# A change to a kernel

A Trainium2 kernel in raw Bass for eight cores. Each change is traced through the code before it is run; then its result is given, and at the end why.

## The inputs

From the reference program:

~~~python
kernel_name = 'mk_adaln_d1_jaxref_2048_691d61'
~~~

The reference program's inputs, by name, type and shape, before any split over the cores:

~~~text
L0_attn_x: float32 [4, 2048, 2048]
L0_attn_Wq: float32 [2048, 2048]
L0_attn_Wk: float32 [2048, 2048]
L0_attn_Wv: float32 [2048, 2048]
L0_attn_Wg: float32 [2048, 48]
L0_attn_Wo: float32 [2048, 2048]
L0_ffn_w_gating: float32 [2, 2048, 8192]
L0_ffn_w_linear: float32 [8192, 2048]
L0_c: float32 [4, 2048]
L0_wmod: float32 [2048, 12288]
~~~

## The kernel

This version passes the check below. Parts that the changes do not touch are left out, as marked.

~~~python
import numpy as np
import ml_dtypes
import concourse.bass as bass
import concourse.mybir as mybir
from concourse.bass_utils import run_bass_kernel_spmd
F32 = mybir.dt.float32
BF16 = mybir.dt.bfloat16
U8 = mybir.dt.uint8
ALU = mybir.AluOpType
AF = mybir.ActivationFunctionType
AX = mybir.AxisListType
BF = ml_dtypes.bfloat16
H, HD, D, NT, OT = 16, 128, 2048, 2048, 1024
NDC = 16
NHC = 64
KAPPA = float(HD) ** -0.5
INVIS = -2097152.0
THR_MIN = -1048576.0
CUR = 4194304.0
KEYOFF = -32768.0
EPS = 1e-5
def _blocks(s):
    own = [2 * j + s for j in range(8)]
    oth = [2 * j for j in range(8)] if s == 1 else [15] + [2 * j - 1 for j in range(1, 8)]
    return own, oth
def _perm_ids(s):
    own, oth = _blocks(s)
    return np.concatenate([np.arange(b * 128, b * 128 + 128) for b in own + oth])
def _consts_for_parity(s):
# ... lines 30 to 35 left out
    c["cosk"] = np.tile(ck, (2, 1)).astype(BF)
# ... lines 37 to 49 left out
    cu = np.zeros((OT, 32), np.float32)
    cu[np.arange(OT), np.arange(OT) // 64] = CUR
    c["curadd"] = np.ascontiguousarray(
        cu.reshape(8, 128, 32).transpose(1, 0, 2).reshape(128, 256)).astype(BF)
# ... lines 54 to 57 left out
    Z = np.zeros((128, 128), np.float32)
    first = np.concatenate([B1, B2 if s == 1 else Z, B1, B2], 1)
    gen = np.concatenate([B1, B2, B1, B2], 1)
    c["swam"] = np.concatenate([first, gen], 1).astype(BF)
    c["tri"] = (KEYOFF * (tk > tq).astype(np.float32)).astype(BF)
    return c
MOD_ORDER = [x for dc in range(16) for x in (16 + dc, dc)] + list(range(32, 96))
def _stage(ins):
    x = np.asarray(ins["L0_attn_x"], dtype=np.float32)
    def f32(n):
        return np.asarray(ins[n], np.float32)
    qkv = np.stack([f32("L0_attn_W" + n).reshape(16, 128, 16, 128) for n in "qkv"])
    wm = f32("L0_wmod").reshape(16, 128, 96, 128)[:, :, MOD_ORDER, :]
    shared = {
# ... lines 72 to 74 left out
        "wg": np.ascontiguousarray(f32("L0_attn_Wg").reshape(16, 128, 48).transpose(1, 0, 2)),
        "wu": np.ascontiguousarray(
            f32("L0_ffn_w_gating").reshape(2, 16, 128, 64, 128).transpose(3, 2, 0, 1, 4)),
        "wl": np.ascontiguousarray(
# ... lines 79 to 83 left out
    for core in range(8):
# ... lines 85 to 89 left out
        m["xoT"] = np.ascontiguousarray(
            x[b][perm[:OT]].T.reshape(16, 128, OT).transpose(1, 0, 2))
        m["cT"] = np.ascontiguousarray(f32("L0_c")[b].reshape(16, 128).T)
        maps.append(m)
    return maps
def _slots():
    out = []
    for g in range(2):
# ... lines 98 to 110 left out
        if g == 1:
            for o in (0, 8):
                for c in range(4):
                    out.append(("D", g, [(o + c, 0, 512, 0)]))
    return out
SLOTS = _slots()
NSL = len(SLOTS)
LAST_OF_G = {max(i for i, s in enumerate(SLOTS) if s[1] == g): g for g in range(2)}
WSEQ = {p: k for k, p in enumerate(i for i, s in enumerate(SLOTS) if s[0] == "W")}
PV_AT = {}
for _p, _s in enumerate(SLOTS):
    PV_AT.setdefault(_p + (3 if _s[0] == "W" else 2), []).append(_p)
G_END = {g: p + 2 for p, g in LAST_OF_G.items()}
N_MM = {"Q": 16, "K": 16, "V": 64}
COST = {"Q": 1.0, "K": 1.0, "V": 0.26}
def _long_tiles(h):
    n = h + 1
    if n == H:
        return []
    return [("Q", n, 0), ("Q", n, 1), ("K", n, 0), ("K", n, 1), ("K", n, 2), ("K", n, 3),
            ("V", n, 0), ("V", n, 1), ("V", n, 2), ("V", n, 3)]
def _small_at(h):
    n = h + 1
    at = {1: [("VC", h, 0)], 11: [("OT", h, 0)]}
    if h < 13:
        at[8] = [("MG", h, 0)]
        at[18] = [("MG", h, 1)]
    if h >= 1:
        at[5] = [("OT", h - 1, 1)]
    if n < H:
        at[16] = [("SC", n, 0)]
        at[20] = [("T", n, 0)]
        at[21] = [("T", n, 1)]
    return at
MG_OF = [("MG", c // 5, 0 if c % 5 < 3 else 1) for c in range(64)]
MG_BLOCKS = {t: [c for c in range(64) if MG_OF[c] == t] for t in MG_OF}
def _pace(h):
    tiles = _long_tiles(h)
    costs = [COST[t[0]] for t in tiles for _ in range(N_MM[t[0]])]
    ends = [int(x) for x in np.cumsum([N_MM[t[0]] for t in tiles])]
    total = sum(costs)
    counts, done_at, i, acc = [], {}, 0, 0.0
    for p in range(NSL):
        n0 = i
        while i < len(costs) and (acc < total * (p + 1) / NSL - 1e-6 or p == NSL - 1):
            acc += costs[i]
            i += 1
        counts.append(i - n0)
        done_at[p] = [t for t, en in zip(tiles, ends) if n0 < en <= i]
    return counts, done_at
PACE = [_pace(h) for h in range(H)]
SMALL = [_small_at(h) for h in range(H)]
START_TILES = [("Q", 0, 0), ("Q", 0, 1), ("K", 0, 0), ("K", 0, 1), ("K", 0, 2), ("K", 0, 3),
               ("V", 0, 0), ("V", 0, 1), ("GT", 0, 0), ("V", 0, 2), ("V", 0, 3),
               ("SC", 0, 0), ("T", 0, 0), ("T", 0, 1)]
PE_ORDER = list(START_TILES)
for _h in range(H):
    for _p in range(NSL):
        PE_ORDER.append(("S", _h, _p))
        PE_ORDER += SMALL[_h].get(_p, [])
        PE_ORDER += PACE[_h][1][_p]
PE_ORDER.append(("OT", H - 1, 1))
F_TILES = [t for t in PE_ORDER if t[0] != "S"]
F_NO = {t: i for i, t in enumerate(F_TILES)}
ACT_KINDS = ("Q", "K", "VC", "OT", "T", "GT", "SC")
DVE_KINDS = ("V", "MG", "SC")
ACT_NO, DVE_NO = {}, {}
for _t in F_TILES:
    if _t[0] in ACT_KINDS:
        ACT_NO[_t] = len(ACT_NO) + 1
    if _t[0] in DVE_KINDS:
        DVE_NO[_t] = len(DVE_NO) + 1
START_BANK = {("K", 0, 0): 0, ("K", 0, 1): 1, ("K", 0, 2): 2, ("K", 0, 3): 3,
              ("Q", 0, 0): 4, ("Q", 0, 1): 5}
F_BANK, F_BEFORE = {}, {}
_kf, _ks, _held = 0, 0, {}
for _t in PE_ORDER:
    if _t in START_BANK:
        F_BANK[_t] = START_BANK[_t]
    elif _t[0] in ("Q", "K", "V"):
        F_BANK[_t] = 6 + _kf % 2
        _kf += 1
    else:
        F_BANK[_t] = 4 + _ks % 2
        _ks += 1
    F_BEFORE[_t] = _held.get(F_BANK[_t])
    _held[F_BANK[_t]] = _t
def _rope_pos(h):
    at = {}
    for p in range(NSL):
        for t in PACE[h][1][p]:
            if t[0] in "QK" and t[2] % 2 == 1:
                at.setdefault(min(p + 2, NSL - 1), []).append(
                    0 if t[0] == "Q" else 1 + t[2] // 2)
    return at
WO_EARLY, WO_FROM = 6, 12
WO_COUNT = [0 if p < WO_FROM else WO_EARLY * 16 * (p - WO_FROM + 1) // (NSL - WO_FROM)
            - WO_EARLY * 16 * (p - WO_FROM) // (NSL - WO_FROM) for p in range(NSL)]
_cum = [sum(WO_COUNT[:p + 1]) for p in range(NSL)]
WO_DONE = {p: [u for u in range(WO_EARLY) if (_cum[p - 1] if p else 0) < 16 * (u + 1) <= _cum[p]]
           for p in range(NSL)}
WO_BANK = [6 + u % 2 if u < 8 else (6, 7, 4, 5)[u % 4] for u in range(32)]
WO_PRIOR = [max([v for v in range(u) if WO_BANK[v] == WO_BANK[u]], default=None) for u in range(32)]
STAT_AT = {}
_v = 0
for _u in range(8, 32):
    STAT_AT[_u] = []
    for _ in range(2):
        if _v <= _u - 2:
            STAT_AT[_u].append(_v)
            _v += 1
STAT_AT[32] = list(range(_v, 32))
UP_ORDER = [(hc, hf) for hf in range(2) for hc in range(3)] + \
           [(hc, hf) for hc in range(3, NHC) for hf in range(2)]
UP_NO = {u: k for k, u in enumerate(UP_ORDER)}
MOD_SLOT = [i % 8 for i in range(32)] + [i % 4 for i in range(64)]
MOD_AFTER = {3: 0, 6: 1, 9: 2, 12: 3, 15: 4}
MOD_VAL, MOD_PRIOR = [], []
_cnt, _lastin = {}, {}
for _i, _s in enumerate(MOD_SLOT):
    _cnt[_s] = _cnt.get(_s, 0) + 16
    MOD_VAL.append(_cnt[_s])
    MOD_PRIOR.append(_lastin.get(_s))
    _lastin[_s] = _i
def build_nc():
    nc = bass.Bass("TRN2", target_bir_lowering=False)
    def din(name, shape, dt=F32):
        return nc.dram_tensor(name, list(shape), dt, kind="ExternalInput").ap()
    xtok = din("xtok", (NT, D))
    xoT = din("xoT", (128, NDC, OT))
    wqkv = din("wqkv", (H, 128, 3, NDC, 128))
    wo = din("wo", (NDC, 128, NDC, 128))
    wg = din("wg", (128, NDC, 48))
    wu = din("wu", (NHC, 128, 2, NDC, 128))
    wl = din("wl", (NDC, 128, NHC, 128))
    wmod = din("wmod", (96, 128, NDC, 128))
    cT = din("cT", (128, 16))
# ... lines 248 to 251 left out
    am_c = din("ameans", (128, 256), BF16)
    cmpadd_c = din("cmpadd", (128, 256), BF16)
    curadd_c = din("curadd", (128, 256), BF16)
    swam_c = din("swam", (128, 1024), BF16)
    tri_c = din("tri", (128, 128), BF16)
    outT = nc.dram_tensor("outT", [D, OT], F32, kind="ExternalOutput").ap()
    x2_dr = nc.dram_tensor("x2_dr", [128, NDC, OT], F32, kind="Internal").ap()
    sem = nc.alloc_semaphore
    c0_ld, c1_ld, wg_ld = sem("c0_ld"), sem("c1_ld"), sem("wg_ld")
    x_ld = [sem(f"x_ld{i}") for i in range(4)]
    wm_ld = [sem(f"wm_ld{i}") for i in range(8)]
    w_ld = [sem(f"w_ld{i}") for i in range(2)]
    sw_ld = [sem(f"sw_ld{i}") for i in range(2)]
    wo_ld = [sem(f"wo_ld{i}") for i in range(NDC)]
    xo_ld = [sem(f"xo_ld{i}") for i in range(NDC)]
    wu_ld = [sem(f"wu_ld{i}") for i in range(3)]
    wl_ld = [sem(f"wl_ld{i}") for i in range(8)]
    x2r_ld = [sem(f"x2r_ld{i}") for i in range(2)]
    out_st = [sem(f"out_st{i}") for i in range(2)]
    x2_st = sem("x2_st")
    silu_e, silu_rdy = sem("silu_e"), sem("silu_rdy")
    dve_ln, st_rdy, act_ln, rs_rdy, nm_rdy = (
        sem("dve_ln"), sem("st_rdy"), sem("act_ln"), sem("rs_rdy"), sem("nm_rdy"))
    xn_rdy, xt_full, xt_evA, xt_evV = sem("xn_rdy"), sem("xt_full"), sem("xt_evA"), sem("xt_evV")
    gm_done, mod_ev, hsc_rdy, gate_e, gate_rdy = (
        sem("gm_done"), sem("mod_ev"), sem("hsc_rdy"), sem("gate_e"), sem("gate_rdy"))
    init_rdy = sem("init_rdy")
    f_full, f_evA, f_evV = sem("f_full"), sem("f_evA"), sem("f_evV")
    s_full, p_rdy, pw_rdy, p_used = sem("s_full"), sem("p_rdy"), sem("pw_rdy"), sem("p_used")
    o_done, cmp_rdy, cmb, cmb_k = sem("o_done"), sem("cmp_rdy"), sem("cmb"), sem("cmb_k")
    rope_mul, rope_done, kc_rdy = sem("rope_mul"), sem("rope_done"), sem("kc_rdy")
    pc_rdy, rank_k, tin_rdy = sem("pc_rdy"), sem("rank_k"), sem("tin_rdy")
    wo_ps, x2_rdy, x2b_rdy, sq_rdy, sq_free = (
        sem("wo_ps"), sem("x2_rdy"), sem("x2b_rdy"), sem("sq_rdy"), sem("sq_free"))
    mod2_k, mod2_rdy, var_k, var_rdy, ln2_a, rstd_rdy, mr_rdy = (
        sem("mod2_k"), sem("mod2_rdy"), sem("var_k"), sem("var_rdy"), sem("ln2_a"),
        sem("rstd_rdy"), sem("mr_rdy"))
    t1_k, t2_rdy, h2_rdy = sem("t1_k"), sem("t2_rdy"), sem("h2_rdy")
    up_ps, gel_rdy, act_rdy = sem("up_ps"), sem("gel_rdy"), sem("act_rdy")
    dn_ps, wl_used, res_rdy = sem("dn_ps"), sem("wl_used"), sem("res_rdy")
    AMAX = 210688
    arena = nc.alloc_sbuf_tensor("ARENA", [128, AMAX], U8)
    PS = nc.alloc_psum_tensor("PS", [128, 8, 512], F32)
    def V_(off, shape, dt):
        per = int(np.prod(shape[1:])) * mybir.dt.size(dt)
        assert off % 32 == 0 and off + per <= AMAX, (off, per)
        ap = arena[0:shape[0], off:off + per].bitcast(dt)
        if len(shape) > 2:
            names = [f"d{i}" for i in range(1, len(shape))]
            ap = ap.rearrange("p (" + " ".join(names) + ") -> p " + " ".join(names),
                              **{n: shape[i + 1] for i, n in enumerate(names)})
        return ap
    A, B, C, DD = 0, 65536, 131072, 163840
    hT = V_(A, [128, NDC, NT], BF16)
    wqkv_sb = V_(B, [128, 2, 3, NDC, 128], BF16)
    K_sb = V_(B + 24576, [128, 2, NT], BF16)
    Q_sb = V_(B + 32768, [128, 2, OT], BF16)
    V_sb = V_(B + 36864, [128, 2, 16, 130], BF16)
    T_sb = V_(B + 45184, [128, 2, OT], BF16)
    raw = V_(B + 49280, [128, 2, 1024], BF16)
    swp = V_(B + 53376, [128, 2, 1024], BF16)
    P_sb = V_(B + 57472, [128, 4, 512], BF16)
    Tin = V_(B + 61568, [128, 8, 128], BF16)
    oT = V_(C, [128, 2, H, 512], BF16)
    cos = V_(DD, [128, NT], BF16)
    sin = V_(DD + 4096, [128, NT], BF16)
    eexp = V_(DD + 8192, [128, NT], BF16)
    ident = V_(DD + 12288, [128, 128], BF16)
    tri = V_(DD + 12544, [128, 128], BF16)
    am = V_(DD + 12800, [128, 256], BF16)
    curadd = V_(DD + 13312, [128, 256], BF16)
    cmpadd = V_(DD + 13824, [128, 256], BF16)
    swam = V_(DD + 14336, [128, 2, 512], BF16)
    SC0 = DD + 32768
    gates = V_(SC0, [128, 8, 48], F32)
    wg_sb = V_(SC0 + 1536, [128, NDC, 48], BF16)
# ... lines 328 to 339 left out
    SM = SC0 + 12800
# ... lines 341 to 345 left out
    silu = V_(SM + 672, [128, 16], BF16)
    mv = V_(SM + 704, [128, 16, 2], F32)
    rstd1 = V_(SM + 832, [128, 16], F32)
    nmr = V_(SM + 896, [128, 16], F32)
    clsc = V_(SM + 960, [128, 48], F32)
    x_sb = V_(C, [128, 4, D], F32)
    bnst = V_(SC0 + 10496, [128, 4, 4, 6], F32)
    XN_OFF = [B + 12288, B + 16384, B + 20480, B + 57472]
    xn = [V_(o, [128, D], BF16) for o in XN_OFF]
    WM_OFF = [DD + 16384 + 4096 * i for i in range(4)] + [B + 45184, B + 28672, B + 49280, B + 53376]
    wm_sb = [V_(o, [128, NDC, 128], BF16) for o in WM_OFF]
    wo_sb = [V_(DD + 16384 + 4096 * dc if dc < 4 else A + 4096 * dc, [128, NDC, 128], BF16)
             for dc in range(NDC)]
    x2 = V_(B, [128, NDC, OT], F32)
    h2 = V_(C, [128, 2, NDC, 512], BF16)
    wu_sb = V_(DD, [128, 3, 2, NDC, 128], BF16)
    t2 = V_(A + 12288, [128, 2, 512], BF16)
    x2b = V_(SC0, [128, 2, 512], BF16)
    sqr = V_(SC0 + 2048, [128, 2, 512], BF16)
    varr = V_(SC0 + 4096, [128, 512], F32)
    rstdr = V_(SC0 + 6144, [128, 512], F32)
    mrr = V_(SC0 + 8192, [128, 512], F32)
    gel = V_(SC0 + 10240, [128, 2, 512], BF16)
    ones = V_(SC0 + 12288, [128, 128], BF16)
    act_lo = V_(A, [128, 32, OT], BF16)
    act_hi = V_(B, [128, 32, OT], BF16)
    WL_OFF = [DD + 24576, DD + 8192, DD + 16384, DD] + [C + 8192 * i for i in range(4)]
    wl_sb = [V_(o, [128, 32, 128], BF16) for o in WL_OFF]
    x2r = V_(SC0, [128, 2, OT], F32)
    def act_at(hc):
        return act_lo[:, hc, :] if hc < 32 else act_hi[:, hc - 32, :]
    def bank(b):
        return PS[:, b, :]
    OALL = PS[:, 0:4, :]
    NF = len(F_TILES)
    def sync_program(e):
        e.dma_start(out=csb, in_=cT).then_inc(c0_ld, 16)
        e.dma_start(out=ident, in_=ident_c).then_inc(c0_ld, 16)
        def load_x(t):
            if t >= 4:
                e.wait_ge(xn_rdy, t - 3)
            e.dma_start(out=x_sb[:, t % 4, :], in_=xtok[t * 128:(t + 1) * 128, :]
                        ).then_inc(x_ld[t % 4], 16)
        for t in range(NDC):
            load_x(t)
        for dst, src in ((cos, cos_c), (sin, sin_c), (eexp, eexp_c), (tri, tri_c), (am, am_c),
                         (cmpadd, cmpadd_c), (curadd, curadd_c),
                         (swam.rearrange("p a n -> p (a n)"), swam_c)):
            e.dma_start(out=dst, in_=src).then_inc(c1_ld, 16)
        def load_xo(dc):
            e.dma_start(out=x2[:, dc, :], in_=xoT[:, dc, :]).then_inc(xo_ld[dc], 16)
        for h in range(H):
            if h == H - 1:
                e.wait_ge(f_full, F_NO[("V", H - 2, 3)] + 1)
                for dc in range(3):
                    load_xo(dc)
            for i in range(3):
                p = 3 * h + i
                second = ("Q", h, 1) if i == 0 else ("K", h, 2 * i - 1)
                e.wait_ge(f_evA, ACT_NO[second])
                if p >= 2:
                    e.wait_ge(rope_done, p - 1)
                e.dma_start(out=swp[0:64, p % 2, :], in_=raw[64:128, p % 2, :]
                            ).then_inc(sw_ld[p % 2], 16)
                e.dma_start(out=swp[64:128, p % 2, :], in_=raw[0:64, p % 2, :]
                            ).then_inc(sw_ld[p % 2], 16)
        e.wait_ge(f_full, F_NO[("V", H - 1, 3)] + 1)
        for dc in range(3, 6):
            load_xo(dc)
        e.wait_ge(f_full, NF)
        for dc in range(6, NDC):
            load_xo(dc)
        for u in range(32):
            hf, dc = u // 16, u % 16
            e.wait_ge(x2_rdy, u + 1)
            e.dma_start(out=x2_dr[:, dc, hf * 512:(hf + 1) * 512],
                        in_=x2[:, dc, hf * 512:(hf + 1) * 512]).then_inc(x2_st, 16)
        e.wait_ge(x2_st, 32 * 16)
        e.wait_ge(h2_rdy, 32)
        outv = outT.rearrange("(c p) t -> p c t", p=128)
        def load_x2r(dc):
            if dc >= 2:
                e.wait_ge(out_st[dc % 2], 16 * (dc // 2))
            e.dma_start(out=x2r[:, dc % 2, :], in_=x2_dr[:, dc, :]).then_inc(x2r_ld[dc % 2], 16)
        load_x2r(0)
        load_x2r(1)
        for dc in range(NDC):
# ... lines 433 to 438 left out
    def gpsimd_program(e):
        def load_mod(c):
            if c >= 36:
                e.wait_ge(f_full, F_NO[MG_OF[c - 36]] + 1)
            elif MOD_PRIOR[c] is not None:
                e.wait_ge(gm_done, MOD_PRIOR[c] + 1)
            e.dma_start(out=wm_sb[MOD_SLOT[c]], in_=wmod[c]).then_inc(wm_ld[MOD_SLOT[c]], 16)
        def load_qkv(h):
            for part in range(3):
                e.dma_start(out=wqkv_sb[:, h % 2, part], in_=wqkv[h, :, part]
                            ).then_inc(w_ld[h % 2], 16)
# ... lines 450 to 460 left out
                load_mod(32 + c)
            if h + 2 < H:
                e.wait_ge(f_full, F_NO[("V", h, 3)] + 1)
                load_qkv(h + 2)
            for c in MG_BLOCKS.get(("MG", h, 1), ()):
                load_mod(32 + c)
        def load_wo(dc):
            e.dma_start(out=wo_sb[dc], in_=wo[dc]).then_inc(wo_ld[dc], 16)
        e.wait_ge(f_full, F_NO[MG_OF[63]] + 1)
        for dc in range(4):
            load_wo(dc)
        e.wait_ge(f_full, F_NO[("V", H - 1, 3)] + 1)
        for dc in range(4, NDC):
            load_wo(dc)
        def load_up(hc):
            e.dma_start(out=wu_sb[:, hc % 3], in_=wu[hc]).then_inc(wu_ld[hc % 3], 16)
        e.wait_ge(rope_done, 3 * H)
        load_up(0)
        e.wait_ge(f_full, NF)
        load_up(1)
        e.wait_ge(wo_ps, 18)
        load_up(2)
        def load_down(u):
            dc, part = u // 2, u % 2
            e.dma_start(out=wl_sb[u % 8], in_=wl[dc, :, part * 32:(part + 1) * 32, :]
                        ).then_inc(wl_ld[u % 8], 16)
        for hc in range(3, NHC):
            e.wait_ge(up_ps, UP_NO[(hc - 3, 1)] + 1)
            load_up(hc)
            if hc == 32:
                e.wait_ge(h2_rdy, 32)
                load_down(0)
        for u in range(1, 4):
            e.wait_ge(up_ps, UP_NO[(60 + u, 1)] + 1)
            load_down(u)
        for u in range(4, 32):
            if u >= 8 and u % 2 == 0:
                e.wait_ge(wl_used, (u - 8) // 2 + 1)
            elif u >= 8:
                e.wait_ge(dn_ps, u - 7)
            load_down(u)
    def tensor_program(e):
        def bank_free(t):
            b = F_BEFORE[t]
            if b is not None and b[0] == "S":
                e.wait_ge(p_rdy, b[1] * NSL + b[2] + 1)
            if b in ACT_NO:
                e.wait_ge(f_evA, ACT_NO[b])
            if b in DVE_NO:
                e.wait_ge(f_evV, DVE_NO[b])
        def proj_tile(t):
            kind, n, i = t
            bank_free(t)
            e.wait_ge(w_ld[n % 2], 48 * (n // 2 + 1))
            part = 0 if kind == "Q" else 1
            for dc in range(NDC):
                mm = e.matmul(bank(F_BANK[t]), wqkv_sb[:, n % 2, part, dc, :],
                              hT[:, dc, i * 512:(i + 1) * 512],
                              start=(dc == 0), stop=(dc == NDC - 1))
                if dc == NDC - 1:
                    mm.then_inc(f_full, 1)
                yield mm
        def v_tile(t):
# ... lines 524 to 526 left out
            for k in range(4):
                c = 4 * i + k
                for dc in range(NDC):
                    mm = e.matmul(bank(F_BANK[t])[:, k * 128:(k + 1) * 128],
                                  hT[:, dc, c * 128:(c + 1) * 128],
                                  wqkv_sb[:, n % 2, 2, dc, :],
                                  start=(dc == 0), stop=(dc == NDC - 1))
                    if k == 3 and dc == NDC - 1:
                        mm.then_inc(f_full, 1)
                    yield mm
        def vc_tile(t):
            h = t[1]
            bank_free(t)
            e.wait_ge(f_evV, DVE_NO[("V", h, 3)])
            for c in range(16):
                mm = e.matmul(bank(F_BANK[t])[:, 0:128], am[:, 30 - 2 * c + 0:158 - 2 * c],
                              V_sb[:, h % 2, c, 0:128], start=(c == 0), stop=(c == 15))
                if c == 15:
                    mm.then_inc(f_full, 1)
                yield mm
        def ot_tile(t):
            _, h, g = t
            bank_free(t)
            for jl in range(4):
                e.wait_ge(cmb, 8 * h + 4 * g + jl + 1)
                mm = e.matmul(bank(F_BANK[t])[:, jl * 128:(jl + 1) * 128],
                              o_sb[:, g, jl, :], ident, start=True, stop=True)
                if jl == 3:
                    mm.then_inc(f_full, 1)
                yield mm
        def sc_tile(t):
            n = t[1]
            bank_free(t)
            e.wait_ge(kc_rdy, 2 * n + 2)
            for j in range(8):
                yield e.matmul(bank(F_BANK[t])[:, j * 32:(j + 1) * 32],
                               Q_sb[:, n % 2, j * 128:(j + 1) * 128], kcmp[:, n % 2, :],
                               start=(j == 0), stop=False)
            yield e.matmul(bank(F_BANK[t])[:, 0:256], ident, cmpadd,
                           start=False, stop=True).then_inc(f_full, 1)
        def t_tile(t):
            _, n, i = t
            bank_free(t)
            e.wait_ge(tin_rdy, 2 * n + 2)
            for k in range(4):
                mm = e.matmul(bank(F_BANK[t])[:, k * 128:(k + 1) * 128],
                              Tin[:, 4 * i + k, :], ident, start=True, stop=True)
                if k == 3:
                    mm.then_inc(f_full, 1)
                yield mm
        def mg_tile(t):
            bank_free(t)
            blocks = MG_BLOCKS[t]
            for k, c in enumerate(blocks):
                e.wait_ge(wm_ld[MOD_SLOT[32 + c]], MOD_VAL[32 + c])
                for dc in range(NDC):
                    mm = e.matmul(bank(F_BANK[t])[:, k:k + 1], wm_sb[MOD_SLOT[32 + c]][:, dc, :],
                                  silu[:, dc:dc + 1], start=(dc == 0), stop=(dc == NDC - 1))
                    if k == len(blocks) - 1 and dc == NDC - 1:
                        mm.then_inc(f_full, 1)
                    yield mm
        def wo_tile(u):
            hf, dc = u // 16, u % 16
            if hf == 0:
                e.wait_ge(wo_ld[dc], 16)
            if u < 2:
                e.wait_ge(f_evV, DVE_NO[("V", H - 1, 3)])
                e.wait_ge(f_evA, ACT_NO[("OT", H - 1, 0)])
            elif WO_PRIOR[u] is not None:
                e.wait_ge(x2_rdy, WO_PRIOR[u] + 1)
            else:
                e.wait_ge(p_rdy, NSL * H)
                e.wait_ge(f_evA, ACT_NO[("OT", H - 1, 1)])
            if u == 16:
                e.wait_ge(f_evA, ACT_NO[("OT", H - 1, 1)])
            for ec in range(NDC):
                mm = e.matmul(bank(WO_BANK[u]), wo_sb[dc][:, ec, :], oT[:, hf, ec, :],
                              start=(ec == 0), stop=(ec == NDC - 1))
                if ec == NDC - 1:
                    mm.then_inc(wo_ps, 1)
                yield mm
        TILE = {"Q": proj_tile, "K": proj_tile, "V": v_tile, "VC": vc_tile, "OT": ot_tile,
                "SC": sc_tile, "T": t_tile, "MG": mg_tile}
        def xt_tile(t):
            e.wait_ge(xn_rdy, t + 1)
            for i in range(4):
                b = 4 * t + i
                if b >= 6 and b % 2 == 0:
                    e.wait_ge(xt_evA, (b - 6) // 2 + 1)
                elif b >= 6:
                    e.wait_ge(xt_evV, (b - 6) // 2 + 1)
                for k in range(4):
# ... lines 619 to 623 left out
        def gemv(dc):
            if dc >= 2:
                e.wait_ge(mod_ev, 2 * (dc - 1))
            for a in range(2):
                c = 2 * dc + a
                e.wait_ge(wm_ld[MOD_SLOT[c]], MOD_VAL[c])
                for kc in range(NDC):
                    mm = e.matmul(bank(6 + dc % 2)[:, a:a + 1], wm_sb[MOD_SLOT[c]][:, kc, :],
                                  silu[:, kc:kc + 1], start=(kc == 0), stop=(kc == NDC - 1))
                mm.then_inc(gm_done, 1)
# ... lines 634 to 642 left out
        for dc in range(NDC):
# ... lines 644 to 648 left out
            for t in START_TILES[0:6]:
                part = 0 if t[0] == "Q" else 1
                mm = e.matmul(bank(F_BANK[t]), wqkv_sb[:, 0, part, dc, :],
                              hT[:, dc, t[2] * 512:(t[2] + 1) * 512],
                              start=(dc == 0), stop=(dc == NDC - 1))
# ... lines 654 to 656 left out
        for t in START_TILES[6:]:
            if t[0] == "GT":
                bank_free(t)
                e.wait_ge(wg_ld, 16)
                for j in range(8):
                    for dc in range(NDC):
                        mm = e.matmul(bank(F_BANK[t])[:, j * 48:(j + 1) * 48],
                                      hT[:, dc, j * 128:(j + 1) * 128], wg_sb[:, dc, :],
                                      start=(dc == 0), stop=(dc == NDC - 1))
                mm.then_inc(f_full, 1)
            elif t[0] == "V":
                for _ in v_tile(t):
                    pass
            elif t[0] == "SC":
                e.wait_ge(c1_ld, 16 * 8)
                for _ in sc_tile(t):
                    pass
            else:
                for _ in t_tile(t):
                    pass
        def scores(h, p):
            kind, g, segs = SLOTS[p]
            gs = h * NSL + p
            if p == 0:
                e.wait_ge(rope_done, 3 * h + 3)
            if kind == "D":
                e.wait_ge(f_evA, ACT_NO[("T", h, g)])
            bank_free(("S", h, p))
            sb = bank(F_BANK[("S", h, p)])
            n = 0
            for (c, q0, wd, c0) in segs:
                qs = slice(g * 512 + q0, g * 512 + q0 + wd)
                mm = e.matmul(sb[:, c0:c0 + wd], K_sb[:, h % 2, c * 128:(c + 1) * 128],
                              Q_sb[:, h % 2, qs], start=(n == 0), stop=(kind == "W" and n == 3))
                n += 1
            if kind == "D":
                for (c, q0, wd, c0) in segs:
                    qs = slice(g * 512 + q0, g * 512 + q0 + wd)
                    diag = c < 8 and c >= 4 * g
                    end = c0 + wd == 512
                    mm = e.matmul(sb[:, c0:c0 + wd], eexp[:, c * 128:(c + 1) * 128],
                                  T_sb[:, h % 2, qs], start=False, stop=end and not diag)
                    if diag:
                        mm = e.matmul(sb[:, c0:c0 + 128], ident, tri, start=False, stop=end)
            mm.then_inc(s_full, 1)
        def pv(h, p):
            kind, g, segs = SLOTS[p]
            gs = h * NSL + p
            grp = 2 * h + g
            if kind == "W":
                e.wait_ge(pw_rdy, 4 * h + WSEQ[p] + 1)
                if p == 0:
                    e.wait_ge(f_evV, DVE_NO[("V", h, 3)])
                    if h == 0:
                        e.wait_ge(init_rdy, 4)
            else:
                e.wait_ge(p_rdy, gs + 1)
            P = P_sb[:, gs % 4, :]
            for (c, q0, wd, c0) in segs:
                for k in range(wd // 128):
                    jl = q0 // 128 + k
                    lhs = P[:, c0 + k * 128:c0 + (k + 1) * 128]
                    if kind == "W":
                        if c < 8 and grp >= 1:
                            e.wait_ge(cmb, 4 * (grp - 1) + jl + 1)
                        mm = e.matmul(bank(jl)[:, 129:258], lhs, V_sb[:, h % 2, c, 0:129],
                                      start=(c < 8), stop=False)
                    else:
                        mm = e.matmul(bank(jl)[:, 0:129], lhs, V_sb[:, h % 2, c, 0:129],
                                      start=False, stop=False)
            mm.then_inc(p_used, 1)
            if p in LAST_OF_G:
                e.wait_ge(f_evA, ACT_NO[("VC", h, 0)])
                for jl in range(4):
                    e.matmul(bank(jl)[:, 258:386],
                             T_sb[:, h % 2, g * 512 + jl * 128:g * 512 + (jl + 1) * 128],
                             vcmp[:, h % 2, :], start=False, stop=True).then_inc(o_done, 1)
        def fillers(h):
            for t in _long_tiles(h):
                for mm in TILE[t[0]](t):
                    yield mm
            if h == H - 1:
                for u in range(WO_EARLY):
                    for mm in wo_tile(u):
                        yield mm
        for h in range(H):
            stream = fillers(h)
            for p in range(NSL):
                scores(h, p)
                if h >= 1:
                    for q in PV_AT.get(NSL + p, ()):
                        pv(h - 1, q)
                for q in PV_AT.get(p, ()):
                    pv(h, q)
                for t in SMALL[h].get(p, ()):
                    for _ in TILE[t[0]](t):
                        pass
                for _ in range(PACE[h][0][p] if h < H - 1 else WO_COUNT[p]):
                    next(stream)
            for _ in stream:
                pass
        for p in range(NSL, NSL + 2):
            for q in PV_AT.get(p, ()):
                pv(H - 1, q)
        for u in range(WO_EARLY, 8):
            for _ in wo_tile(u):
                pass
        for _ in ot_tile(("OT", H - 1, 1)):
            pass
        def stats(u):
            hf, dc = u // 16, u % 16
            e.wait_ge(x2b_rdy, u + 1)
            e.matmul(bank(hf), ones, x2b[:, u % 2, :], start=(dc == 0), stop=(dc == 15))
            e.wait_ge(sq_rdy, u + 1)
            e.matmul(bank(2 + hf), ones, sqr[:, u % 2, :], start=(dc == 0), stop=(dc == 15)
                     ).then_inc(sq_free, 1)
        for u in range(8, 32):
            for _ in wo_tile(u):
                pass
            for v in STAT_AT[u]:
                stats(v)
        for v in STAT_AT[32]:
            stats(v)
        for k, (hc, hf) in enumerate(UP_ORDER):
            e.wait_ge(wu_ld[hc % 3], 16 * (hc // 3 + 1))
            if k == 0:
                e.wait_ge(x2_rdy, 32)
                e.wait_ge(h2_rdy, 16)
            if k == 2:
                e.wait_ge(var_rdy, 2)
            if k == 3:
                e.wait_ge(h2_rdy, 32)
            if k >= 4:
                e.wait_ge(act_rdy, k - 3)
            for proj in range(2):
                for dc in range(NDC):
                    mm = e.matmul(bank(2 * ((k + 2) % 4) + proj), wu_sb[:, hc % 3, proj, dc, :],
                                  h2[:, hf, dc, :], start=(dc == 0), stop=(dc == NDC - 1))
            mm.then_inc(up_ps, 1)
        for u in range(32):
            dc, part = u // 2, u % 2
            e.wait_ge(wl_ld[u % 8], 16 * (u // 8 + 1))
            if u == 0:
                e.wait_ge(act_rdy, 125)
            if u == 1:
                e.wait_ge(act_rdy, 128)
            for hf in range(2):
                if part == 0 and dc >= 4:
                    e.wait_ge(res_rdy, 2 * (dc - 4) + hf + 1)
                for hl in range(32):
                    mm = e.matmul(bank((2 * dc + hf + 4) % 8), wl_sb[u % 8][:, hl, :],
                                  act_at(part * 32 + hl)[:, hf * 512:(hf + 1) * 512],
                                  start=(part == 0 and hl == 0), stop=(part == 1 and hl == 31))
                if part == 1:
                    mm.then_inc(dn_ps, 1)
                elif hf == 1:
                    mm.then_inc(wl_used, 1)
    def scalar_program(e):
        e.wait_ge(c0_ld, 32)
        e.activation(silu1, csb, AF.Exp, scale=-1.0).then_inc(silu_e, 1)
        def xt_out(t):
            for i in (0, 2):
                b = 4 * t + i
                e.wait_ge(xt_full, b + 1)
                e.activation(hT[:, 4 * i:4 * i + 4, t * 128:(t + 1) * 128],
                             bank(b % 6).rearrange("p (c n) -> p c n", c=4), AF.Copy
                             ).then_inc(xt_evA, 1)
# ... lines 824 to 838 left out
        def drain(t):
            kind, n, i = t
            src = bank(F_BANK[t])
            e.wait_ge(f_full, F_NO[t] + 1)
            if kind == "VC":
                e.activation(vcmp[:, n % 2, :], src[:, 0:128], AF.Copy).then_inc(f_evA, 1)
            elif kind in "QK":
                p = 3 * n + (0 if kind == "Q" else 1 + i // 2)
                if p >= 2:
                    e.wait_ge(rope_done, p - 1)
                e.activation(raw[:, p % 2, (i % 2) * 512:(i % 2 + 1) * 512], src, AF.Copy
                             ).then_inc(f_evA, 1)
            elif kind == "OT":
                e.activation(oT[:, i, n, :], src, AF.Copy).then_inc(f_evA, 1)
            elif kind == "SC":
                if n >= 1:
                    e.wait_ge(tin_rdy, 2 * n)
                e.activation(pc.rearrange("p a b -> p (a b)"), src[:, 0:256], AF.Exp,
                             scale=KAPPA / 64.0).then_inc(f_evA, 1)
            elif kind == "T":
                e.activation(T_sb[:, n % 2, i * 512:(i + 1) * 512], src, AF.Copy
                             ).then_inc(f_evA, 1)
            elif kind == "GT":
                e.activation(gates.rearrange("p a b -> p (a b)"), src[:, 0:384], AF.Exp,
                             scale=-1.0).then_inc(f_evA, 1)
        def cmp_out(h, g):
            grp = 2 * h + g
            e.wait_ge(o_done, 4 * grp + 4)
            if grp >= 1:
                e.wait_ge(cmb, 4 * grp)
            e.activation(t_sb, OALL[:, :, 258:386], AF.Copy).then_inc(cmp_rdy, 1)
# ... lines 870 to 872 left out
        for h in range(H):
            for p in range(NSL):
                gs = h * NSL + p
                e.wait_ge(s_full, gs + 1)
                if gs >= 4:
                    e.wait_ge(p_used, gs - 3)
                e.activation(P_sb[:, gs % 4, :], bank(F_BANK[("S", h, p)]), AF.Exp, scale=KAPPA
                             ).then_inc(p_rdy, 1)
                if p == G_END[1] - NSL and h >= 1:
                    cmp_out(h - 1, 1)
# ... lines 883 to 889 left out
        def apply2(k):
            hf, dc = k // 16, k % 16
            e.wait_ge(t2_rdy, k + 1)
            e.activation(h2[:, hf, dc, :], t2[:, k % 2, :], AF.Identity,
                         bias=modv[:, 48 + dc:49 + dc], scale=onepc[:, 16 + dc:17 + dc]
                         ).then_inc(h2_rdy, 1)
        def rstd2(hf):
            e.wait_ge(var_rdy, hf + 1)
            e.activation(varr, varr, AF.Ln, bias=epsv).then_inc(ln2_a, 1)
            e.wait_ge(ln2_a, hf + 1)
            e.activation(rstdr, varr, AF.Exp, scale=-0.5).then_inc(rstd_rdy, 1)
# ... lines 901 to 919 left out
        for k in range(128):
            e.wait_ge(up_ps, k + 1)
            if k >= 2:
                e.wait_ge(act_rdy, k - 1)
            e.activation(gel[:, k % 2, :], bank(2 * ((k + 2) % 4)), AF.Gelu_apprx_tanh
                         ).then_inc(gel_rdy, 1)
    def vector_program(e):
# ... lines 927 to 938 left out
        def stats1(t):
            nonlocal lnk
            e.wait_ge(x_ld[t % 4], 16 * (t // 4 + 1))
            for q in range(4):
                e.bn_stats(out=bnst[:, t % 4, q, :], in_=x_sb[:, t % 4, q * 512:(q + 1) * 512]
                           ).then_inc(dve_ln, 1)
                lnk += 1
            e.wait_ge(dve_ln, lnk)
            e.bn_aggr(out=mv[:, t, :], in_=bnst[:, t % 4]).then_inc(st_rdy, 1)
        def xt_out(t):
            for i in (1, 3):
                b = 4 * t + i
                e.wait_ge(xt_full, b + 1)
                e.tensor_copy(hT[:, 4 * i:4 * i + 4, t * 128:(t + 1) * 128],
                              bank(b % 6).rearrange("p (c n) -> p c n", c=4)
                              ).then_inc(xt_evV, 1)
        def mod_evac(dc):
            e.wait_ge(gm_done, 2 * dc + 2)
            e.tensor_scalar(onepc[:, dc:dc + 1], bank(6 + dc % 2)[:, 0:1], 1.0, None, ALU.add
                            ).then_inc(mod_ev, 1)
            e.tensor_copy(modv[:, dc:dc + 1], bank(6 + dc % 2)[:, 1:2]).then_inc(mod_ev, 1)
# ... lines 960 to 974 left out
        for dc in range(NDC):
# ... lines 976 to 999 left out
        def top8(t):
# ... lines 1001 to 1003 left out
            e.tensor_tensor(rank.rearrange("p a b -> p (a b)"), bank(F_BANK[t])[:, 0:256],
                            curadd, ALU.add).then_inc(f_evV, 1)
            e.wait_ge(f_evV, DVE_NO[t])
            for j in range(8):
                e.max(out=mx[:, j, :], in_=rank[:, j, :]).then_inc(rank_k, 1)
# ... lines 1009 to 1027 left out
        def drain(t):
            kind, n, i = t
            e.wait_ge(f_full, F_NO[t] + 1)
            if kind == "V":
                e.tensor_copy(V_sb[:, n % 2, 4 * i:4 * i + 4, 0:128],
                              bank(F_BANK[t]).rearrange("p (c d) -> p c d", c=4)
                              ).then_inc(f_evV, 1)
            elif kind == "MG":
                blocks = MG_BLOCKS[t]
                e.tensor_copy(modv[:, 32 + blocks[0]:33 + blocks[-1]],
                              bank(F_BANK[t])[:, 0:len(blocks)]).then_inc(f_evV, 1)
            elif kind == "SC":
                top8(t)
        ck = 0
        def combine(h, g):
# ... lines 1043 to 1049 left out
            if h >= 1:
                e.wait_ge(f_full, F_NO[("OT", h - 1, g)] + 1)
            for jl in range(4):
                e.scalar_tensor_tensor(t_sb[:, jl, :], bank(jl)[:, 0:128], cof[:, jl, 0:1],
# ... lines 1054 to 1089 left out
        def residual(u):
            hf, dc = u // 16, u % 16
            if hf == 0:
                e.wait_ge(xo_ld[dc], 16)
            e.wait_ge(wo_ps, u + 1)
            x2u = x2[:, dc, hf * 512:(hf + 1) * 512]
            e.scalar_tensor_tensor(x2u, bank(WO_BANK[u]), modv[:, 32 + dc:33 + dc], x2u,
                                   ALU.mult, ALU.add).then_inc(x2_rdy, 1)
        for h in range(H):
            ropes = _rope_pos(h)
            if h == H - 1:
                e.wait_ge(f_evV, DVE_NO[MG_OF[63]])
                clamp(32)
                clamp(80)
# ... lines 1104 to 1106 left out
            for p in range(NSL):
                gs = h * NSL + p
                if p in WSEQ:
                    e.wait_ge(p_rdy, gs + 1)
                    which = 0 if p == 0 else 1
                    e.tensor_tensor(P_sb[:, gs % 4, :], P_sb[:, gs % 4, :], swam[:, which, :],
# ... lines 1113 to 1127 left out
        def norm2(hf):
            nonlocal vk
            e.wait_ge(sq_free, 16 * hf + 16)
            if hf == 1:
                e.wait_ge(t2_rdy, 16)
            e.tensor_scalar(mrr, bank(hf), 1.0 / D, None, ALU.mult).then_inc(var_k, 1)
            e.wait_ge(var_k, vk + 1)
            e.tensor_tensor(rstdr, mrr, mrr, ALU.mult).then_inc(var_k, 1)
            e.wait_ge(var_k, vk + 2)
            vk += 2
            e.scalar_tensor_tensor(varr, bank(2 + hf), 1.0 / D, rstdr, ALU.mult, ALU.subtract
                                   ).then_inc(var_rdy, 1)
        def norm2b(hf):
            e.wait_ge(rstd_rdy, hf + 1)
            e.tensor_tensor(mrr, mrr, rstdr, ALU.mult).then_inc(mr_rdy, 1)
            e.wait_ge(mr_rdy, hf + 1)
        def apply2(k):
            hf, dc = k // 16, k % 16
            if k >= 2:
                e.wait_ge(h2_rdy, k - 1)
            e.tensor_tensor(t2[:, k % 2, :], x2[:, dc, hf * 512:(hf + 1) * 512], rstdr, ALU.mult
                            ).then_inc(t1_k, 1)
            e.wait_ge(t1_k, k + 1)
            e.tensor_tensor(t2[:, k % 2, :], t2[:, k % 2, :], mrr, ALU.subtract
                            ).then_inc(t2_rdy, 1)
# ... lines 1153 to 1167 left out
        for k, (hc, hf) in enumerate(UP_ORDER):
# ... lines 1169 to 1173 left out
        for dc in range(NDC):
# ... lines 1175 to 1183 left out
        def _(eng):
            sync_program(eng)
        @blk.gpsimd
        def _(eng):
            gpsimd_program(eng)
        @blk.tensor
        def _(eng):
            tensor_program(eng)
        @blk.vector
        def _(eng):
            vector_program(eng)
        @blk.scalar
        def _(eng):
            scalar_program(eng)
    return nc
def kernel(**inputs):
    maps = _stage(inputs)
    nc = build_nc()
    res = run_bass_kernel_spmd(nc, maps, core_ids=list(range(8)))
    out = np.zeros((4, NT, D), np.float32)
    for core in range(8):
        b, s = core // 2, core % 2
        own = _perm_ids(s)[0:OT]
        oTv = np.asarray(res.results[core]["outT"])
        out[b, own] = oTv.T
    return out
~~~

## The check

Each version is built for the chip and then run in the instruction-level simulator with its race detector on. The run must end, and the outputs must be finite and agree with the reference within bounds. A version can fail by a data race, a semaphore race, a deadlock, NaN or inf, wrong values, a read of memory that it has not written, or a refusal by the build. The simulator fills memory that was never written with NaN and refuses most reads of bytes that still belong to an earlier tile.

## Change 1, to the kernel above

~~~diff
--- before.py
+++ after.py
@@ -123,15 +123,19 @@
 G_END = {g: p + 2 for p, g in LAST_OF_G.items()}
 N_MM = {"Q": 16, "K": 16, "V": 64}
 COST = {"Q": 1.0, "K": 1.0, "V": 0.26}
+LATE_V = [("V", H - 1, 1), ("V", H - 1, 3)]
+LATE_SLOTS = 6
 def _long_tiles(h):
     n = h + 1
     if n == H:
-        return []
-    return [("Q", n, 0), ("Q", n, 1), ("K", n, 0), ("K", n, 1), ("K", n, 2), ("K", n, 3),
-            ("V", n, 0), ("V", n, 1), ("V", n, 2), ("V", n, 3)]
+        return LATE_V
+    qk = [("Q", n, 0), ("Q", n, 1), ("K", n, 0), ("K", n, 1), ("K", n, 2), ("K", n, 3)]
+    if n == H - 1:
+        return qk + [("V", n, 0), ("V", n, 2)]
+    return qk + [("V", n, 0), ("V", n, 1), ("V", n, 2), ("V", n, 3)]
 def _small_at(h):
     n = h + 1
-    at = {1: [("VC", h, 0)], 11: [("OT", h, 0)]}
+    at = {1 if h < H - 1 else LATE_SLOTS: [("VC", h, 0)], 11: [("OT", h, 0)]}
     if h < 13:
         at[8] = [("MG", h, 0)]
         at[18] = [("MG", h, 1)]
@@ -149,10 +153,11 @@
     costs = [COST[t[0]] for t in tiles for _ in range(N_MM[t[0]])]
     ends = [int(x) for x in np.cumsum([N_MM[t[0]] for t in tiles])]
     total = sum(costs)
+    nsl = NSL if h < H - 1 else LATE_SLOTS
     counts, done_at, i, acc = [], {}, 0, 0.0
     for p in range(NSL):
         n0 = i
-        while i < len(costs) and (acc < total * (p + 1) / NSL - 1e-6 or p == NSL - 1):
+        while i < len(costs) and (acc < total * (p + 1) / nsl - 1e-6 or p >= nsl - 1):
             acc += costs[i]
             i += 1
         counts.append(i - n0)
@@ -209,7 +214,8 @@
 _cum = [sum(WO_COUNT[:p + 1]) for p in range(NSL)]
 WO_DONE = {p: [u for u in range(WO_EARLY) if (_cum[p - 1] if p else 0) < 16 * (u + 1) <= _cum[p]]
            for p in range(NSL)}
-WO_BANK = [6 + u % 2 if u < 8 else (6, 7, 4, 5)[u % 4] for u in range(32)]
+_ot = F_BANK[("OT", H - 1, 1)]
+WO_BANK = [6 + u % 2 if u < 8 else (9 - _ot, _ot, 6, 7)[u % 4] for u in range(32)]
 WO_PRIOR = [max([v for v in range(u) if WO_BANK[v] == WO_BANK[u]], default=None) for u in range(32)]
 STAT_AT = {}
 _v = 0
@@ -220,8 +226,8 @@
             STAT_AT[_u].append(_v)
             _v += 1
 STAT_AT[32] = list(range(_v, 32))
-UP_ORDER = [(hc, hf) for hf in range(2) for hc in range(3)] + \
-           [(hc, hf) for hc in range(3, NHC) for hf in range(2)]
+UP_ORDER = [(hc, hf) for hf in range(2) for hc in range(4)] + \
+           [(hc, hf) for hc in range(4, NHC) for hf in range(2)]
 UP_NO = {u: k for k, u in enumerate(UP_ORDER)}
 MOD_SLOT = [i % 8 for i in range(32)] + [i % 4 for i in range(64)]
 MOD_AFTER = {3: 0, 6: 1, 9: 2, 12: 3, 15: 4}
@@ -264,7 +270,7 @@
     sw_ld = [sem(f"sw_ld{i}") for i in range(2)]
     wo_ld = [sem(f"wo_ld{i}") for i in range(NDC)]
     xo_ld = [sem(f"xo_ld{i}") for i in range(NDC)]
-    wu_ld = [sem(f"wu_ld{i}") for i in range(3)]
+    wu_ld = [sem(f"wu_ld{i}") for i in range(4)]
     wl_ld = [sem(f"wl_ld{i}") for i in range(8)]
     x2r_ld = [sem(f"x2r_ld{i}") for i in range(2)]
     out_st = [sem(f"out_st{i}") for i in range(2)]
@@ -358,7 +364,7 @@
              for dc in range(NDC)]
     x2 = V_(B, [128, NDC, OT], F32)
     h2 = V_(C, [128, 2, NDC, 512], BF16)
-    wu_sb = V_(DD, [128, 3, 2, NDC, 128], BF16)
+    wu_sb = V_(DD, [128, 4, 2, NDC, 128], BF16)
     t2 = V_(A + 12288, [128, 2, 512], BF16)
     x2b = V_(SC0, [128, 2, 512], BF16)
     sqr = V_(SC0 + 2048, [128, 2, 512], BF16)
@@ -369,7 +375,7 @@
     ones = V_(SC0 + 12288, [128, 128], BF16)
     act_lo = V_(A, [128, 32, OT], BF16)
     act_hi = V_(B, [128, 32, OT], BF16)
-    WL_OFF = [DD + 24576, DD + 8192, DD + 16384, DD] + [C + 8192 * i for i in range(4)]
+    WL_OFF = [DD + 8192 * i for i in range(4)] + [C + 8192 * i for i in range(4)]
     wl_sb = [V_(o, [128, 32, 128], BF16) for o in WL_OFF]
     x2r = V_(SC0, [128, 2, OT], F32)
     def act_at(hc):
@@ -412,8 +418,13 @@
         e.wait_ge(f_full, F_NO[("V", H - 1, 3)] + 1)
         for dc in range(3, 6):
             load_xo(dc)
+        e.wait_ge(s_full, NSL * (H - 1))
+        load_xo(6)
+        e.wait_ge(s_full, NSL * H)
+        load_xo(7)
+        load_xo(8)
         e.wait_ge(f_full, NF)
-        for dc in range(6, NDC):
+        for dc in range(9, NDC):
             load_xo(dc)
         for u in range(32):
             hf, dc = u // 16, u % 16
@@ -473,24 +484,23 @@
         for dc in range(4, NDC):
             load_wo(dc)
         def load_up(hc):
-            e.dma_start(out=wu_sb[:, hc % 3], in_=wu[hc]).then_inc(wu_ld[hc % 3], 16)
+            e.dma_start(out=wu_sb[:, hc % 4], in_=wu[hc]).then_inc(wu_ld[hc % 4], 16)
         e.wait_ge(rope_done, 3 * H)
         load_up(0)
         e.wait_ge(f_full, NF)
         load_up(1)
         e.wait_ge(wo_ps, 18)
         load_up(2)
+        e.wait_ge(wo_ps, 20)
+        load_up(3)
         def load_down(u):
             dc, part = u // 2, u % 2
             e.dma_start(out=wl_sb[u % 8], in_=wl[dc, :, part * 32:(part + 1) * 32, :]
                         ).then_inc(wl_ld[u % 8], 16)
-        for hc in range(3, NHC):
-            e.wait_ge(up_ps, UP_NO[(hc - 3, 1)] + 1)
+        for hc in range(4, NHC):
+            e.wait_ge(up_ps, UP_NO[(hc - 4, 1)] + 1)
             load_up(hc)
-            if hc == 32:
-                e.wait_ge(h2_rdy, 32)
-                load_down(0)
-        for u in range(1, 4):
+        for u in range(4):
             e.wait_ge(up_ps, UP_NO[(60 + u, 1)] + 1)
             load_down(u)
         for u in range(4, 32):
@@ -594,8 +604,9 @@
                 e.wait_ge(f_evA, ACT_NO[("OT", H - 1, 0)])
             elif WO_PRIOR[u] is not None:
                 e.wait_ge(x2_rdy, WO_PRIOR[u] + 1)
+            elif u == 8:
+                e.wait_ge(p_rdy, NSL * H)
             else:
-                e.wait_ge(p_rdy, NSL * H)
                 e.wait_ge(f_evA, ACT_NO[("OT", H - 1, 1)])
             if u == 16:
                 e.wait_ge(f_evA, ACT_NO[("OT", H - 1, 1)])
@@ -706,9 +717,11 @@
             if kind == "W":
                 e.wait_ge(pw_rdy, 4 * h + WSEQ[p] + 1)
                 if p == 0:
-                    e.wait_ge(f_evV, DVE_NO[("V", h, 3)])
+                    e.wait_ge(f_evV, DVE_NO[("V", h, 3 if h < H - 1 else 2)])
                     if h == 0:
                         e.wait_ge(init_rdy, 4)
+                elif g == 1 and h == H - 1:
+                    e.wait_ge(f_evV, DVE_NO[("V", h, 3)])
             else:
                 e.wait_ge(p_rdy, gs + 1)
             P = P_sb[:, gs % 4, :]
@@ -751,7 +764,7 @@
                 for t in SMALL[h].get(p, ()):
                     for _ in TILE[t[0]](t):
                         pass
-                for _ in range(PACE[h][0][p] if h < H - 1 else WO_COUNT[p]):
+                for _ in range(PACE[h][0][p] + (WO_COUNT[p] if h == H - 1 else 0)):
                     next(stream)
             for _ in stream:
                 pass
@@ -778,19 +791,19 @@
         for v in STAT_AT[32]:
             stats(v)
         for k, (hc, hf) in enumerate(UP_ORDER):
-            e.wait_ge(wu_ld[hc % 3], 16 * (hc // 3 + 1))
+            e.wait_ge(wu_ld[hc % 4], 16 * (hc // 4 + 1))
             if k == 0:
                 e.wait_ge(x2_rdy, 32)
                 e.wait_ge(h2_rdy, 16)
             if k == 2:
                 e.wait_ge(var_rdy, 2)
-            if k == 3:
+            if k == 4:
                 e.wait_ge(h2_rdy, 32)
             if k >= 4:
                 e.wait_ge(act_rdy, k - 3)
             for proj in range(2):
                 for dc in range(NDC):
-                    mm = e.matmul(bank(2 * ((k + 2) % 4) + proj), wu_sb[:, hc % 3, proj, dc, :],
+                    mm = e.matmul(bank(2 * ((k + 2) % 4) + proj), wu_sb[:, hc % 4, proj, dc, :],
                                   h2[:, hf, dc, :], start=(dc == 0), stop=(dc == NDC - 1))
             mm.then_inc(up_ps, 1)
         for u in range(32):
~~~

### Trace

Step 1. The diff, in order.
- `LATE_V`, `LATE_SLOTS = 6`, `_long_tiles`: head 14's stream loses V(15,1) and V(15,3), which become head 15's stream.
- `_small_at`: VC(15) moves from slot 1 to slot 6.
- `_pace`: head 15 spreads its tiles over 6 slots. `total` for head 14 changes because its tile list does.
- `WO_BANK`: from u=8 the order is (9-_ot, _ot, 6, 7).
- `UP_ORDER`: four leading hc per half instead of three.
- `wu_ld`, `wu_sb`: four slots. `WL_OFF` is now in plain order.
- `sync_program`: x2 loads of dc 6, 7 and 8 move earlier, behind `s_full`.
- `gpsimd_program`: `load_up(3)` behind `wo_ps` 20, reuse distance 4, and `load_down(0)` moves after the up loop.
- `wo_tile`, `pv`, the head loop and the up loop: waits and indices follow the above.

Step 2. wu slots. Each is 2*16*128*2 = 8192 bytes, so slot 3 is DD+24576..DD+32768, ending at SC0. Those bytes hold `wo_sb[2]` and `wo_sb[3]`, last read by u=18 and u=19. `e.wait_ge(wo_ps, 20)` closes it. Slot 2 keeps `wo_ps` 18. For hc=4 the wait is UP_NO[(0,1)]+1 = 5, so slot 0 has been read by k=0 and k=4. For hc=63 it is on (59,1). Load_down(u) for u=0..3 waits for (60+u,1), and hc 60+u used slot u, which is exactly `DD + 8192 * u`. These agree.

Step 3. Up banks. k=3 is now (3,0) on banks 2 and 3. It reads h2 half 0, covered by `h2_rdy` 16 at k=0. Banks 2 and 3 were last read by norm2's `varr` operation, covered by `var_rdy` 2 at k=2. k=4 is (0,1), the first reader of half 1, and waits `h2_rdy` 32. Nothing is lost.

Step 4. x2 rows. Row dc is at B+4096*dc. Row 6 is K_sb slot 0, last read by head 14's scores; `s_full` NSL*15 counts those. Row 7 is K_sb slot 1 and row 8 is both Q_sb slots, covered by `s_full` NSL*16. Rows 3 to 5 are wqkv slot 1 and still wait for V(15,3). Closed by those waits.

Step 5. WO banks. The last item before OT(15,1) on the alternating banks 4 and 5 is the last score slot, so bank 9-_ot holds that score. u=8 waits `p_rdy` NSL*H and u=9 waits for the drain of OT(15,1). u=10 on bank 6 has prior u=6 and waits `x2_rdy` 7. u=0 waits for V(15,3), which is now the last user of bank 7. In order.

Step 6. Head 15 pacing. total = 128*0.26 = 33.28 over 6 slots. V(15,1) ends at p=2 and V(15,3) at p=5, before VC at p=6. The g=0 pv waits for V(15,2) and the g=1 W pv for V(15,3). `_slots` is partly left out, so which key blocks g=0 uses is not fully printed. The drains on ScalarE and VectorE in the head loop are left out as well. No verdict rests on either.

Step 7. Head 14 pacing. Its tiles are now Q, Q, K, K, K, K, V0, V2. Does K(15,3) still finish before the things scheduled after it? The costs are 96 matmuls at 1.0 plus 128 at 0.26, so total = 96 + 33.28 = 129.28; before the change it was 96 + 66.56 = 162.56. NSL is at least 22, because `at[21]` holds ("T", n, 1) and the wait `ACT_NO[("T", h, g)]` needs that tile to be in `PE_ORDER`.

With NSL = 22:
- First trip, p=0: limit 129.28/22 = 5.88, so 6 matmuls.
- Middle trip, p=10: limit 129.28*11/22 = 64.64, so 65 issued.
- p=15: limit 129.28*16/22 = 94.02. The loop adds while acc < 94.02: at acc = 94 it adds one more and stops at 95.

So after slot 15, 95 of the 96 Q and K matmuls are issued. K(15,3) is the sixth 16-matmul tile, and its last matmul, the one with `mm.then_inc(f_full, 1)`, is number 96. It falls in slot 16. A larger NSL only lowers the limit at p=15. In the passing version the limit at p=15 was 162.56*16/22 = 118.2, so all 96 were out.

Step 8. What else is in slot 16? `at[16] = [("SC", n, 0)]` for h=14 is SC(15). The head loop on TensorE runs `for t in SMALL[h].get(p, ())` to its end before `for _ in range(PACE[h][0][p] ...)`: `next(stream)`. So SC(15) is issued whole before matmul 96. `sc_tile` begins with `e.wait_ge(kc_rdy, 2 * n + 2)`, that is 32, before its first matmul.

Step 9. Can `kc_rdy` reach 32 without matmul 96? The rope body, which increments it, is left out. The printed schedule is: `_rope_pos` puts a rope after each odd-numbered Q or K tile, two K pairs per head, and SC(n) waits for 2n+2, two counts per head. The second K pair of head 15 includes K(15,3). Its swap on the sync queue waits `f_evA` for `("K", h, 2 * i - 1)` with i=2, which is K(15,3). The ScalarE drain of K(15,3) waits `f_full` F_NO+1, and `f_full` comes only from matmul 96 for that tile. Compressed keys of blocks that K(15,3) has not produced cannot be ready.

`_rope_pos(14)` agrees: K(15,3) is in `done_at[16]`, so its rope is at min(18, 21) = 18, later than SC(15) at 16. TensorE therefore waits at SC(15) for a rope that needs a matmul behind that wait in its own stream. The TensorE page of the Trainium skill says that matmuls start and complete in program order and only weight loads are pulled ahead, so matmul 96 cannot pass the blocked tile.

Step 10. Can the wait be met earlier by a surplus? At head 0, SC(0) waits for 2, and each head raises the target by 2. A surplus would let SC(0) read kcmp before K(0,3) was roped, so the counts are tight. `F_NO` also orders SC(15) before K(15,3), which fits the issue order and does not relieve it. Heads 0 to 13 keep ten tiles, with K(n,3) finished by slot 12, so the kernel proceeds until head 14.

Step 11. Weighing. The buffer, bank and semaphore moves of steps 2 to 5 hold. The shortened tile list of head 14 slows Q and K so that K(15,3)'s last matmul lies just behind SC(15) on TensorE. That circle does not depend on timing: TensorE stops at `kc_rdy` 32, ScalarE and the sync queue wait for K(15,3), and rope for that pair never runs. The forecast is a deadlock in head 14, slot 16.

Verdict before the run: it deadlocks (chance of passing: 3 in 100).

### Result

The version deadlocked.

~~~text
DeadlockException: Deadlock detected!
simulate(): machine quiescent with 5 timeline(s) still parked — deadlock:
  Core 0: PE waits for DVE, DVE waits for PE.
  Core 0: PE is stuck at I-13171 (EventSemaphore, just before kernel.py:572): kc_rdy (Sem198) is 31 and must be >= 32. DVE I-22779 (TensorReduce, kernel.py:1009) would add 1, but comes 31 instructions after I-22748, where DVE is stuck.
  Core 0: DVE is stuck at I-22748 (EventSemaphore, just before kernel.py:1017): f_full (Sem185) is 271 and must be >= 272. PE I-13180 (Matmult, kernel.py:575) would add 1, but comes 9 instructions after I-13171, where PE is stuck; 11 more instructions would add to it.
  Core 0: PL is stuck at I-681 (EventSemaphore, just before kernel.py:479): f_full (Sem185) is 271 and must be >= 280. PE I-13180 (Matmult, kernel.py:575) would add 1, but comes 9 instructions after I-13171, where PE is stuck; 11 more instructions would add to it.
  Core 0: ACT is stuck at I-25144 (EventSemaphore, just before kernel.py:869): f_full (Sem185) is 271 and must be >= 272. PE I-13180 (Matmult, kernel.py:575) would add 1, but comes 9 instructions after I-13171, where PE is stuck; 11 more instructions would add to it.
  Core 0: SP is stuck at I-274 (EventSemaphore, just before kernel.py:414): f_evA (Sem186) is 185 and must be >= 187. ACT I-25146 (Activation, kernel.py:869) would add 1, but comes 2 instructions after I-25144, where ACT is stuck; 7 more instructions would add to it.
~~~

## Trying a fix

Steps 7 to 9 found this fault. PE's `kc_rdy` 31 of 32 is SC(15); SP's `f_evA` 185 of 187 is K(15,3), with SC(15) the 186th drain, so SC(15) precedes K(15,3). One repair is to restore head 14's pace; charging `total` for the two moved V tiles does so and keeps the move.

~~~diff
--- before.py
+++ after.py
@@ -154,4 +154,6 @@
     ends = [int(x) for x in np.cumsum([N_MM[t[0]] for t in tiles])]
     total = sum(costs)
+    if h == H - 2:
+        total += len(LATE_V) * N_MM["V"] * COST["V"]
     nsl = NSL if h < H - 1 else LATE_SLOTS
     counts, done_at, i, acc = [], {}, 0, 0.0
~~~

Head 14's total is 162.56 again, so with 22 slots K(15,3) ends in slot 12 and its rope stands at 14, ahead of SC(15) in slot 16. V(15,2) takes the place V(15,1) had, by slot 17, and no matmul is lost or added. Banks follow tile order and stay as they were. The risk is head 15 and what follows it, which the deadlock hid: late V drains and early x2 loads, partly in left-out loops. The printed waits cover them. Chance of passing: 87 in 100.

The patched version passed the check.

The run confirms that restoring head 14's total removes the deadlock, and that nothing else in change 1 fails the check; it tested no hunk alone, and the patched version was not run on a chip. The patch cures the order and keeps the moved V tiles. It gives up spreading head 14's shorter stream over all slots: with 22, its last four hold no filler. A smaller `nsl` for head 14 was another place. That "the printed waits cover them" is a guess where loops are left out.

## Why change 1 failed

The rule comes from the code: `sc_tile` waits for two `kc_rdy` counts per head, and TensorE issues a slot's SMALL tiles before that slot's `next(stream)` trips. Every K tile of the next head must therefore end in a slot before SC's. That alone is not enough: the rope that gives the count must also come before SC's drain in the DVE stream, and `_rope_pos` puts it up to two slots after the K tile ends. A K tile that ends in slot 15 would have its rope at 17, behind an SC drain at 16, if the left-out DVE loop follows these slots, as the message suggests. No wait enforces this order; the slots that `_pace`, `_rope_pos` and `_small_at` set do. The passing kernel was protected by its ten tiles, whose V cost raised the per-slot limit for the Q and K matmuls in front of them.

A chip would hang too (not run): the waits are unsatisfiable, which the Trainium skill's page on debugging hangs lists as a cause.

The trace in hindsight. Steps 7 to 9 decided it: 95 of the 96 Q and K matmuls before SC(15), recounted and right for NSL = 22. Step 11 is false in one clause: "ScalarE and the sync queue wait for K(15,3)". ACT is parked at `f_full` 272, SC(15)'s own count; only SP waits for K(15,3). The trace also missed that DVE stops at that same count ahead of the rope's last increment, which closes the PE and DVE pair that the message names. Step 9 inferred the rope from `_rope_pos` and the waits, its body being left out; the message places the missing count in a TensorReduce on DVE. The patched version's pass bears out steps 2 to 6 in the simulator.

To carry over. When tiles are taken out of a paced filler stream, recompute `total` and the slot in which each remaining tile ends, and compare it with the fixed slots of tiles that wait on its results in the same engine's order. Do the same for the engine between them: its work on the tile must come before any wait of its own for the tile that depends on it.
